# A change to a kernel

A Trainium2 kernel in raw Bass. Each change is traced through the code before it is run; then its result is given, and at the end why.

## The inputs

From the reference program:

~~~python
kernel_name = 'mk_flamingo_gated_d1_seqx_r8_8b3bd0'
~~~

The reference program's inputs, by name, type and shape:

~~~text
x: float32 [2, 256, 256]
ctx_512: float32 [2, 512, 64]
g_xattn: float32 [1]
g_ffn: float32 [1]
L0_xattn_Wq: float32 [256, 256]
L0_xattn_Wkv_expand: float32 [512, 64]
L0_xattn_Wout: float32 [256, 256]
L0_ffn_router_weight: float32 [64, 256]
L0_ffn_gate_up_proj: float32 [64, 256, 192]
L0_ffn_down_proj: float32 [64, 96, 256]
~~~

## The kernel

This version passes the check below. Parts that the changes do not touch are left out, as marked.

~~~python
from contextlib import ExitStack
import concourse.bass as bass
from concourse import mybir
ALU = mybir.AluOpType
ACT = mybir.ActivationFunctionType
AX = mybir.AxisListType
F32 = mybir.dt.float32
BF16 = mybir.dt.bfloat16
F16 = mybir.dt.float16
F32R = mybir.dt.float32r
U32 = mybir.dt.uint32
P = 128
B, S, H = 2, 256, 256
NH, HD, L = 16, 16, 64
E, I, TOPK, CAP = 64, 96, 8, 128
TILES = B * S // P
QT = S // P
KC = H // P
HP = 32
GROUPS = NH * HD // P
QUADS = B * NH // 4
RESERVED = 32
EPS = 1e-5
BIG = 1e30
WORK = 4352
XW = H + E
Y_RING = 4
XE_RING = 5
XE_SEMS = 8
EARLY = 50
SHARED = 2
GATHERED = TILES - SHARED
NO_TOKEN = TILES * P
NO_ROW = EARLY * CAP
CHUNK = 4
ROUTES = ((0, 1), (2,), (3,))
ROWS = GATHERED * TOPK
RANKS = TILES * TOPK
SINGLES = 8
FAR = 1024
MAGIC = float(3 << 22)
NOT_CHOSEN = -1e30
RANK_CHUNKS = 2
LEAD = 5
GAIN = 6
ROWS_FROM = EARLY + 4
def flamingo_moe(nc, x, ctx_kv, g_xattn, g_ffn, wq, wkv, wout, router, gate_up, down, out):
    with ExitStack() as stack:
        def sb(name, shape, dt=F32):
            return stack.enter_context(nc.sbuf_tensor(name, shape, dt))
        def sem(name):
            return stack.enter_context(nc.semaphore(name))
        scores = stack.enter_context(nc.psum_tensor("scores", [P, 4, 512], F32))
        bank = [scores[:, j, :] for j in range(4)]
        bank += [stack.enter_context(nc.psum_tensor(f"bank{i}", [P, 512], F32)) for i in range(4, 8)]
        xn2_dram = nc.dram_tensor("xn2_dram", (TILES * P + 1, XW), F32, kind="Internal").ap()
        ye_dram = nc.dram_tensor("ye_dram", (EARLY * CAP + 1, H), F32, kind="Internal").ap()
        gate_w = sb("gate_w", [P, E, KC * 2 * I])
        down_all = sb("down_all", [P, E, H])
        x_sb = sb("x_sb", [P, TILES, H])
        xn = sb("xn", [P, TILES, H])
        ident = sb("ident", [P, P])
# ... lines 63 to 67 left out
        earlier = sb("earlier", [P, P], BF16)
# ... lines 69 to 76 left out
        tgates = sb("tgates", [P, 2])
# ... lines 78 to 85 left out
        share = sb("share", [P, TILES])
# ... lines 87 to 95 left out
        work = sb("work", [P, WORK])
        def carver(tensor, words):
            used = [0]
            def take(n, dt=F32, parts=P):
                a = tensor[0:parts, used[0]:used[0] + n]
                used[0] += n
                assert used[0] <= words
                return a if dt == F32 else a.bitcast(dt)
            return take
# ... lines 105 to 141 left out
        rp = take(TILES * E).rearrange("p (t e) -> p t e", t=TILES)
# ... lines 143 to 151 left out
        def used_up(word):
            return (word - 1) // (KC * 2 * I) + 1
        def xe_of(e):
            if e < XE_RING:
                return xe[:, e, :], 0
            if e < XE_SEMS:
                at = (e - XE_RING) * XW
                return xn[:].rearrange("p t h -> p (t h)")[:, at:at + XW], 0
            at = (e - XE_SEMS) * XW
            return used_gates[:, at:at + XW], used_up(at + XW)
        def weight_of(e):
            return xe_of(e)[0][:, H + e:H + e + 1]
        def row_of(c):
            at = (E - XE_SEMS) * XW + c * H
            return used_gates[:, at:at + H], used_up(at + H)
        def y_bank(e):
            return bank[0 if e % 2 else 2]
        x_in = [sem(f"x_in{b}") for b in range(B)]
        wq_in, ctx_in, wkv_in, wout_in, router_in, gates_in = (
            sem(n) for n in ("wq_in", "ctx_in", "wkv_in", "wout_in", "router_in", "gates_in"))
        gate_w_in, gate_w_late_in, down_w_in = sem("gate_w_in"), sem("gate_w_late_in"), sem("down_w_in")
        ident_built, eps_built, consts, warm_built = sem("ident_built"), sem("eps_built"), sem("consts"), sem("warm_built")
        parity_built, v_zeroed, k_act, k_dve = sem("parity_built"), sem("v_zeroed"), sem("k_act"), sem("k_dve")
        wkv_turned, ctx_turned, wq_turned, router_turned, wout_turned, xn_turned = (
            sem(n) for n in ("wkv_turned", "ctx_turned", "wq_turned", "router_turned", "wout_turned", "xn_turned"))
        wqT_done, wkvT_done, ctxT_done, woT_done, rT_done = (
            sem(n) for n in ("wqT_done", "wkvT_done", "ctxT_done", "woT_done", "rT_done"))
        xn_done, xnT_act, xnT_dve = sem("xn_done"), sem("xnT_act"), sem("xnT_dve")
        var_done, log_done, rstd_done = sem("var_done"), sem("log_done"), sem("rstd_done")
        k_mm, v_mm, v_done = sem("k_mm"), sem("v_mm"), sem("v_done")
# ... lines 182 to 185 left out
        attT_done, projected, x1_done = (sem(n) for n in ("attT_done", "projected", "x1_done"))
# ... lines 187 to 189 left out
        top_done, logits_exped, selected, counted, placed, weighted = (
            sem(n) for n in ("top_done", "logits_exped", "selected", "counted", "placed", "weighted"))
# ... lines 192 to 195 left out
        xe_in = [sem(f"xe_in{i}") for i in range(XE_SEMS)]
        xe_turned, xeT_done, gu_mm, silu_done, hid_done, hid_turned, hT_done, y_mm, y_done = (
            sem(n) for n in ("xe_turned", "xeT_done", "gu_mm", "silu_done", "hid_done", "hid_turned",
                             "hT_done", "y_mm", "y_done"))
        y_out = [sem(f"y_out{i}") for i in range(Y_RING)]
        y_high_done, y_low_done, scatter_done, scattered = (
            sem(n) for n in ("y_high_done", "y_low_done", "scatter_done", "scattered"))
        zero_built, zero_stored = sem("zero_built"), sem("zero_stored")
        row_in = [sem(f"row_in{c}") for c in range(ROWS)]
        out_done, stored = sem("out_done"), sem("stored")
        dve_step = sem("dve_step")
        n_consts = [0]
        x_tiles = x.rearrange("b (t p) h -> p (b t) h", p=P)
        out_tiles = out.rearrange("b (t p) h -> p (b t) h", p=P)
        def quad_of(i):
            return i // 4, i % 4 // 2, i % 2
        def turned_tops_in(i):
            return bank[4 if i == 0 else 7 if i < QUADS - 1 else 0]
        def logits_of(t):
            return (bank[7][:, 0:E], bank[7][:, E:2 * E], bank[5][:, 0:E], bank[6][:, 0:E])[t]
        def counts_of(n):
            a = (bank[1][:, 0:2 * E], bank[3][:, 2 * P:2 * P + E], bank[4][:, 2 * P:2 * P + E])[n]
            return a.rearrange("p (t e) -> p t e", e=E)
        def projected_in(n):
            return (bank[7], bank[7], bank[2])[n]
        def turned_in(n):
            return (bank[7], bank[3], bank[4])[n]
        def tiles_of(n):
            return slice(ROUTES[n][0], ROUTES[n][-1] + 1)
        def halves(b):
            return b[:].rearrange("p (g t) -> p g t", g=GROUPS)
        block = stack.enter_context(nc.Block())
        @block.sync
        def _(sp):
            def load_x(b):
                sp.dma_start(x_sb[:, QT * b:QT * b + QT, :], x_tiles[:, QT * b:QT * b + QT, :]).then_inc(x_in[b], 16)
            load_x(0)
            sp.dma_start(wq_sb, wq.rearrange("(o p) i -> p o i", p=P)).then_inc(wq_in, 16)
            load_x(1)
            sp.dma_start(wout_sb, wout.rearrange("(o p) i -> p o i", p=P)).then_inc(wout_in, 16)
            sp.dma_start(router_sb, router).then_inc(router_in, 16)
            sp.wait_ge(x_in[0], 16)
            sp.wait_ge(wkv_in, 16)
            sp.wait_ge(ctx_in, 32)
            sp.wait_ge(wq_in, 16)
            sp.wait_ge(x_in[1], 16)
            def load_gate(e, signal):
                sp.dma_start(gate_w[:, e:e + CHUNK, :].rearrange("p e (c f) -> p e c f", c=KC),
                             gate_up[e:e + CHUNK].rearrange("e (c p) f -> p e c f", c=KC)).then_inc(signal, 16)
            for e in range(0, E, CHUNK):
                if e < RESERVED:
                    load_gate(e, gate_w_in)
                sp.dma_start(down_w[:, e:e + CHUNK, :],
                             down[e:e + CHUNK].rearrange("e i h -> i e h")).then_inc(down_w_in, 16)
            sp.wait_ge(zero_built, 1)
            sp.dma_start(xn2_dram[NO_TOKEN:NO_TOKEN + 1, :], zero_row).then_inc(zero_stored, 16)
            sp.dma_start(ye_dram[NO_ROW:NO_ROW + 1, :], zero_row[:, 0:H]).then_inc(zero_stored, 16)
            def store_weights(n):
                sp.wait_ge(weighted, n + 1)
                tiles = tiles_of(n)
                sp.dma_start(xn2_dram[tiles.start * P:tiles.stop * P, H:XW].rearrange("(t p) e -> p t e", p=P),
                             rp[:, tiles, :]).then_inc(xn2_stored, 16)
            store_weights(0)
            for t in range(QT, TILES):
                sp.wait_ge(xn2_done, t + 1)
                sp.dma_start(xn2_dram[t * P:t * P + P, 0:H], xn[:, t, :]).then_inc(xn2_stored, 16)
            store_weights(1)
            store_weights(2)
            late = RESERVED
            for e in range(EARLY):
                sp.wait_ge(y_done, e + 1)
                sp.dma_start(ye_dram[e * CAP:e * CAP + CAP, :], y_sb[e % Y_RING]).then_inc(y_out[e % Y_RING], 16)
                if e % 2 == 0 and late < E:
                    if late == E - RANK_CHUNKS * CHUNK:
                        sp.wait_ge(all_slots, 1)
                    load_gate(late, gate_w_late_in)
                    late += CHUNK
            for t in range(TILES):
                sp.wait_ge(out_done, t + 1)
                sp.dma_start(out_tiles[:, t, :], xn[:, t, :]).then_inc(stored, 16)
            sp.wait_ge(stored, 16 * TILES)
            sp.wait_ge(gate_w_late_in, 16 * ((E - RESERVED) // CHUNK))
        @block.gpsimd
        def _(pool):
            def const(ins):
                n_consts[0] += 1
                ins.then_inc(consts, 1)
            pool.dma_start(gates[:, 0:1], g_xattn.partition_broadcast(P)).then_inc(gates_in, 16)
            pool.dma_start(gates[:, 1:2], g_ffn.partition_broadcast(P)).then_inc(gates_in, 16)
            pool.memset(ident[:], 0.0).then_inc(ident_built, 1)
            pool.wait_ge(ident_built, 1)
            pool.affine_select(out=ident[:], in_=ident[:], compare_op=ALU.not_equal, fill=1.0, base=0,
# ... lines 288 to 303 left out
            def count_up(out, pattern, base, per_partition):
                const(pool.iota(out, pattern=pattern, base=base, channel_multiplier=per_partition,
                                allow_small_or_imprecise_dtypes=True))
# ... lines 307 to 315 left out
            def causal_probs(i):
                for p in range(2):
                    pool.wait_ge(exped, 4 * i + 2 * p + 2)
                    for c in (0, 2):
                        part = probT[i % 2][:, 2 * p:2 * p + 2, c * P:c * P + P]
                        pool.affine_select(out=part, in_=part, compare_op=ALU.is_ge, fill=0.0, base=0,
                                           pattern=[[0, 2], [1, P]], channel_multiplier=-1).then_inc(causal, 1)
            for i in range(QUADS):
                causal_probs(i)
            for t in ROUTES[0]:
                pool.wait_ge(xn2_done, t + 1)
                pool.dma_start(xn2_dram[t * P:t * P + P, 0:H], xn[:, t, :]).then_inc(xn2_first_stored, 16)
            pool.wait_ge(zero_stored, 32)
            pool.wait_ge(xn2_first_stored, 16 * QT)
            pool.wait_ge(xn2_stored, 16 * (QT + len(ROUTES)))
            last_token, last_row = pool.to_reg(NO_TOKEN), pool.to_reg(NO_ROW)
            for e in range(E):
# ... lines 333 to 339 left out
                if e >= SINGLES:
                    pool.wait_ge(gu_mm, max(free_after, e - LEAD - (e - SINGLES) // GAIN))
                pool.indirect_dma_start(
                    out=rows, out_offset=None, in_=xn2_dram,
                    in_offset=bass.IndirectOffsetOnAxis(ap=slot_token[:, e:e + 1], axis=0),
                    bounds_check=last_token, oob_is_err=False).then_inc(xe_in[e % XE_SEMS], 16)
            for r in range(Y_RING):
                pool.wait_ge(y_out[r], 16 * len(range(r, EARLY, Y_RING)))
            pool.wait_ge(rows_ready, 1)
            for c in range(ROWS):
                rows, free_after = row_of(c)
                pool.wait_ge(gu_mm, max(free_after, min(E, ROWS_FROM + 2 * c // 3)))
                pool.indirect_dma_start(
                    out=rows, out_offset=None, in_=ye_dram,
                    in_offset=bass.IndirectOffsetOnAxis(ap=row8[:, c:c + 1], axis=0),
                    bounds_check=last_row, oob_is_err=False).then_inc(row_in[c], 16)
        @block.tensor
        def _(pe):
            def turn_blocks(pairs, signal):
                for src, d in pairs:
                    k, m = src.shape
                    last = nc.tensor.transpose(d, src, ident[0:k, 0:k])
                last.then_inc(signal, 1)
            def stay_warm(b, times):
                for _ in range(times):
                    nc.tensor.matmul(b[:], warm[:], warm[:].unsqueeze(1).broadcast_to([P, 4, P]), start=True, stop=True)
            def keys(g, b):
                nc.tensor.matmul(bank[5 + b][:, g * S:g * S + S], wkvT[:, g * P:g * P + P], ctxT[:, b * S:b * S + S],
                                 start=True, stop=True).then_inc(k_mm, 1)
            def values_in(b, into):
                for t in range(QT):
                    last = nc.tensor.matmul(into[:, t * H:t * H + H], ctxT[:, (QT * b + t) * P:(QT * b + t + 1) * P],
                                            wkvT[:, H:2 * H], start=True, stop=True)
                last.then_inc(v_mm, 1)
            def queries(g, b, into):
                for k in range(KC):
                    last = nc.tensor.matmul(into, wqT[:, k, g * P:g * P + P], xnT[:, k, b * S:b * S + S],
                                            start=(k == 0), stop=(k == KC - 1))
                last.then_inc(q_mm, 1)
            def turn_xn(b, k, into):
                turn_blocks([(xn[:, QT * b + t, k * P:k * P + P], into[:, t * P:t * P + P]) for t in range(QT)], xn_turned)
# ... lines 381 to 395 left out
            def turn_tops(i):
                pe.wait_ge(topped, 2 * i + 2)
                turn_blocks([(tops[:, i % 2, t, :], turned_tops_in(i)[:, t * P:t * P + P]) for t in range(QT)], tops_turned)
# ... lines 399 to 426 left out
            def project(n):
                pe.wait_ge(attT_done, GROUPS * (1 if n == 0 else B))
                for c, t in enumerate(ROUTES[n]):
                    for g in range(GROUPS):
                        last = nc.tensor.matmul(projected_in(n)[:, c * H:c * H + H], attT[:, g, t % QT * P:t % QT * P + P],
                                                woT[:, g, :], start=(g == 0), stop=(g == GROUPS - 1))
                last.then_inc(projected, 1)
            def turn_xn2(n):
                pe.wait_ge(xn2_done, ROUTES[n][-1] + 1)
                turn_blocks([(xn[:, t, k * P:k * P + P], turned_in(n)[:, (c * KC + k) * P:(c * KC + k + 1) * P])
                             for c, t in enumerate(ROUTES[n]) for k in range(KC)], xn2_turned)
            def logits(n):
                pe.wait_ge(xn2T_done, n + 1)
                for t in ROUTES[n]:
                    for k in range(KC):
                        last = nc.tensor.matmul(logits_of(t), xn2T[:, t % QT, k, :], rT[:, k, :],
                                                start=(k == 0), stop=(k == KC - 1))
                last.then_inc(logits_done, 1)
            def count(n):
                pe.wait_ge(selected, n + 1)
                for c, t in enumerate(ROUTES[n]):
                    for q in range(t + 1):
                        last = nc.tensor.matmul(counts_of(n)[:, c, :], earlier[:] if q == t else ones[:],
                                                rselb[:, q, :], start=(q == 0), stop=(q == t))
                last.then_inc(counted, 1)
# ... lines 452 to 550 left out
            stay_warm(bank[3], 6)
            project(1)
            project(2)
            pe.wait_ge(exped, 4 * QUADS)
            stay_warm(bank[5], 6)
            turn_xn2(1)
            logits(1)
            turn_xn2(2)
            logits(2)
            pe.wait_ge(x1_done, len(ROUTES))
            stay_warm(bank[2], 2)
            for n in (1, 2):
                count(n)
            pe.wait_ge(gate_w_in, 16 * (RESERVED // CHUNK))
            pe.wait_ge(down_w_in, 16 * (E // CHUNK))
            def find_slots(e):
                pe.wait_ge(onehot_done, e + 1)
                if e:
                    pe.wait_ge(slots_done, e)
                for t in range(TILES):
                    last = nc.tensor.matmul(bank[0][:, 0:1], onehot[e % 2][:, t, :], ids16[:, t:t + 1],
                                            start=(t == 0), stop=(t == TILES - 1))
                last.then_inc(slots_mm, 1)
            def find_ranked(t):
                pe.wait_ge(ranked_done, t + 1)
                for k in range(TOPK):
                    r = t * TOPK + k
                    last = nc.tensor.matmul(bank[7][:, TILES * E:TILES * E + E], rank_place[t][:, k, :],
                                            rank_expert[:, r, :], start=(r == 0), stop=(r == RANKS - 1))
                last.then_inc(ranked_mm, 1)
            def turn_rows(e):
                pe.wait_ge(xe_in[e % XE_SEMS], 16 * (e // XE_SEMS) + 16)
                if e:
                    pe.wait_ge(xeT_done, e)
                rows = xe_of(e)[0][:, 0:H].rearrange("s (c p) -> s c p", c=KC)
                for c in range(KC):
                    last = nc.tensor.transpose(bank[1][:, c * P:c * P + P], rows[:, c, :], ident[:])
                last.then_inc(xe_turned, 1)
            def gate_up_of(e):
                if e == RESERVED:
                    pe.wait_ge(gate_w_late_in, 16 * ((E - RESERVED) // CHUNK))
                pe.wait_ge(xeT_done, e + 1)
                if e >= 2:
                    pe.wait_ge(hid_done, e - 1)
                for c in range(KC):
                    last = nc.tensor.matmul(bank[3 + e % 2][:, 0:2 * I], xeT[e % 2][:, c, :],
                                            gate_w[:, e, c * 2 * I:(c + 1) * 2 * I], start=(c == 0), stop=(c == KC - 1))
                last.then_inc(gu_mm, 1)
            def scatter_of(e):
                pe.wait_ge(scatter_done, e + 1)
                pe.wait_ge(y_high_done, e + 1)
                pe.wait_ge(y_low_done, e + 1)
                for t in range(SHARED if e < EARLY else TILES):
                    first = e == (0 if t < SHARED else EARLY)
                    for part in (0, 1):
                        last = nc.tensor.matmul(bank[6 + t // 2][:, t % 2 * H:t % 2 * H + H],
                                                scatter[e % 2][:, t * P:t * P + P], (y_high, y_low)[part][e % 2][:],
                                                start=(first and t % 2 == 0 and part == 0),
                                                stop=(e == E - 1 and part == 1), skip_group_check=True)
                last.then_inc(scattered, 1)
            def down_of(e):
                pe.wait_ge(hT_done, e + 1)
                if e >= 2:
                    pe.wait_ge(y_done, e - 1)
                elif e == 1:
                    pe.wait_ge(slots_done, SINGLES)
                nc.tensor.matmul(y_bank(e)[:, 0:H], hT[e % 2], down_w[:, e, :], start=True, stop=True).then_inc(y_mm, 1)
            def turn_hidden(e):
                pe.wait_ge(hid_done, e + 1)
                if e:
                    pe.wait_ge(hT_done, e)
                nc.tensor.transpose(bank[5][0:I, 0:P], hid[e % 2], ident[:]).then_inc(hid_turned, 1)
            for e in range(SINGLES - 2):
                find_slots(e)
                stay_warm(bank[4], 2)
            stay_warm(bank[4], 6)
            for s in range(-1, E + 4):
                if s + 1 < E and s:
                    turn_rows(s + 1)
                if 0 <= s < E:
                    gate_up_of(s)
                if s == 0:
                    turn_rows(s + 1)
                if s in (0, 1):
                    find_slots(SINGLES - 2 + s)
                if s == 1:
                    find_ranked(0)
                    find_ranked(1)
                elif s in (3, 4):
                    find_ranked(s - 1)
                if 0 <= s - 4:
                    if s - 4 == EARLY:
                        pe.wait_ge(all_slots, 1)
                    scatter_of(s - 4)
                if 0 <= s - 2 < E:
                    down_of(s - 2)
                if 0 <= s - 1 < E:
                    turn_hidden(s - 1)
        @block.scalar
        def _(act):
            copy = nc.scalar.copy
            act.dma_start(wkv_sb, wkv.rearrange("(p r) l -> p r l", r=4)).then_inc(wkv_in, 16)
            for b in range(B):
                act.dma_start(ctx_sb[:, QT * b:QT * b + QT, :],
                              ctx_kv[b, 0:S, :].rearrange("(p t) l -> p t l", t=QT)).then_inc(ctx_in, 16)
            nc.scalar.preload_act_table_set("natural_log_exp_and_others")
            def spread(n, tiles):
                act.wait_ge(eps_built, 1)
                act.wait_ge(var_done, n + 1)
                nc.scalar.activation(logvar[:, tiles], mv[:, tiles, 1], ACT.Ln, bias=eps[:]).then_inc(log_done, 1)
                act.wait_ge(log_done, n + 1)
                nc.scalar.activation(rstd[:, tiles], logvar[:, tiles], ACT.Exp, scale=-0.5).then_inc(rstd_done, 1)
            def keys(y, b):
                nc.scalar.activation(kT[:, y, :, b * S:b * S + S], halves(bank[5 + b]), ACT.Identity,
                                     bias=minus_one[:, y:y + 1], scale=parity[:, y:y + 1]).then_inc(k_act, 1)
            def keep_values(b, a):
                v_in = a[:].rearrange("p (t h d) -> p t h d", t=QT, d=HD)
                for y in range(2):
                    copy(v_sb[:, QT * b:QT * b + QT, y::2, y * HD:y * HD + HD], v_in[:, :, y::2, :]).then_inc(v_done, 1)
            def queries(y, b, into, a):
                nc.scalar.activation(into, a, ACT.Copy, scale=parity[:, y:y + 1]).then_inc(q_act, 1)
            act.wait_ge(wkv_turned, 1)
            copy(wkvT, bank[6][0:L, :]).then_inc(wkvT_done, 1)
            act.wait_ge(ctx_turned, 1)
            copy(ctxT, bank[7][0:L, :]).then_inc(ctxT_done, 1)
            spread(0, slice(0, QT))
            act.wait_ge(wq_turned, 1)
# ... lines 678 to 682 left out
            act.wait_ge(xn_turned, 2)
            copy(xnT[:, 1, 0:S], bank[1][:, 0:S]).then_inc(xnT_act, 1)
            spread(1, slice(QT, TILES))
            act.wait_ge(q_dve, 1)
# ... lines 687 to 694 left out
            def exps(i, p):
                if i >= 2 and p == 0:
                    act.wait_ge(pv_done, i - 1)
                for j in (2 * p, 2 * p + 1):
                    act.wait_ge(scored_again, 4 * i + j + 1)
                    nc.scalar.activation(probT[i % 2][:, j, :], bank[4 + j % 2][:, 0:3 * P], ACT.Exp).then_inc(exped, 1)
            def invert_sums(pair):
                act.wait_ge(pv_done, 2 * pair + 2)
                if pair:
                    act.wait_ge(attT_done, pair)
                nc.scalar.activation(rden, bank[6][:, S:2 * S], ACT.Ln).then_inc(den_logged, 1)
                act.wait_ge(den_logged, pair + 1)
                nc.scalar.activation(rden, rden, ACT.Exp, scale=-1.0).then_inc(rden_done, 1)
            def keep_xn2T(n):
                act.wait_ge(xn2_turned, n + 1)
                tiles = slice(0, QT) if n == 0 else slice(n - 1, n)
                wide = len(ROUTES[n]) * KC * P
                copy(xn2T[:, tiles].rearrange("p t k n -> p (t k n)"), turned_in(n)[:, 0:wide]).then_inc(xn2T_done, 1)
            def exp_logits(n):
                act.wait_ge(top_done, n + 1)
                for t in ROUTES[n]:
                    nc.scalar.activation(exp8[:, t, :], top[:, t, :], ACT.Exp, bias=negtop[:, t:t + 1],
                                         accum_out=sum8[:, t:t + 1])
                act.wait_ge(selected, n + 1)
                for t in ROUTES[n]:
                    nc.scalar.activation(rp[:, t, :], logits_of(t), ACT.Exp,
                                         bias=negtop[:, t:t + 1]).then_inc(logits_exped, 1)
            for i in range(QUADS):
# ... lines 723 to 727 left out
                if i == 0:
                    act.wait_ge(xn_turned, 4)
                    copy(xnT[:, :, S:2 * S], halves(bank[7])).then_inc(xnT_act, 1)
                elif i == 1:
                    act.wait_ge(q_mm, 4)
# ... lines 733 to 737 left out
                elif i == 3:
                    act.wait_ge(wout_turned, 1)
                    copy(woT.rearrange("p g n -> p (g n)"), bank[7][:]).then_inc(woT_done, 1)
                    act.wait_ge(gates_in, 32)
                    nc.scalar.activation(tgates[:], gates[:], ACT.Exp, scale=2.0).then_inc(gates_exped, 1)
                elif i == 4:
                    act.wait_ge(router_turned, 1)
                    copy(rT[:].rearrange("p k n -> p (k n)"), bank[7][:, 0:KC * E]).then_inc(rT_done, 1)
                elif i == 6:
                    keep_xn2T(0)
# ... lines 748 to 759 left out
            for s in range(-1, E + 3):
                if s + 1 < E:
                    e = s + 1
                    act.wait_ge(xe_turned, e + 1)
                    if e >= 2:
                        act.wait_ge(gu_mm, e - 1)
                    copy(xeT[e % 2].rearrange("p k t -> p (k t)"), bank[1][:, 0:KC * P]).then_inc(xeT_done, 1)
                if 0 <= s < E:
                    e = s
                    act.wait_ge(gu_mm, e + 1)
                    if e >= 2:
                        act.wait_ge(hid_done, e - 1)
                    nc.scalar.activation(sil[e % 2], bank[3 + e % 2][:, 0:I], ACT.Silu).then_inc(silu_done, 1)
                if 0 <= s - 2 < E:
                    e = s - 2
                    act.wait_ge(y_mm, e + 1)
                    if e >= Y_RING:
                        act.wait_ge(y_low_done, e - Y_RING + 1)
                        act.wait_ge(y_out[e % Y_RING], 16 * min(e // Y_RING, len(range(e % Y_RING, EARLY, Y_RING))))
                    nc.scalar.activation(y_sb[e % Y_RING], y_bank(e)[:, 0:H], ACT.Copy,
                                         scale=weight_of(e)).then_inc(y_done, 1)
                if 0 <= s - 1 < E:
                    e = s - 1
                    act.wait_ge(hid_turned, e + 1)
                    if e >= 2:
                        act.wait_ge(y_mm, e - 1)
                    copy(hT[e % 2], bank[5][0:I, 0:P]).then_inc(hT_done, 1)
        @block.vector
        def _(dve):
            v = nc.vector
            steps = [0]
            def then(ins):
                steps[0] += 1
                ins.then_inc(dve_step, 1)
                dve.wait_ge(dve_step, steps[0])
            v.memset(warm[:], 1.0).then_inc(warm_built, 1)
            v.memset(parity[:, 0:1], 0.0)
# ... lines 797 to 807 left out
            v.memset(v_sb.rearrange("p t h w -> p (t h w)"), 0.0).then_inc(v_zeroed, 1)
            def moments(tiles):
                for t in tiles:
                    last = v.bn_stats(stats[:, t, :], x_sb[:, t, :])
                then(last)
                for t in tiles:
                    last = v.bn_aggr(mv[:, t, :], stats[:, t, :])
                last.then_inc(var_done, 1)
            def normalise(n, tiles, signal):
                dve.wait_ge(rstd_done, n + 1)
                for t in tiles:
                    v.tensor_scalar(xn[:, t, :], x_sb[:, t, :], mv[:, t, 0:1], rstd[:, t:t + 1],
                                    ALU.subtract, ALU.mult).then_inc(signal, 1)
            def tops_of(i, t):
                y = i % 2
                return tops[:, y, t, HD * (1 - y)::HP]
            def find_tops(i):
                if i >= 2:
                    dve.wait_ge(tops_turned, i - 1)
                dve.wait_ge(scored, 4 * i + 4)
                v.tensor_reduce(tops_of(i, 0), scores[:, :, 0:P], AX.X, ALU.max).then_inc(topped, 1)
                v.tensor_reduce(tops_of(i, 1), scores[:, :, P:3 * P], AX.X, ALU.max).then_inc(topped, 1)
            def shift(i):
                b, g, y = quad_of(i)
                dve.wait_ge(tops_turned, i + 1)
                if i >= 2:
                    dve.wait_ge(scored_again, 4 * i - 4)
                v.tensor_tensor(shifted[i % 2], turned_tops_in(i)[:, 0:S], qT[:, y, g, b * S:b * S + S], ALU.add).then_inc(shifted_done, 1)
            def normalise_values(pair):
                dve.wait_ge(rden_done, pair + 1)
                if pair >= GROUPS:
                    dve.wait_ge(projected, 1)
                v.tensor_tensor(attT[:, pair % GROUPS, :], bank[6][:, 0:S], rden, ALU.mult).then_inc(attT_done, 1)
            dve.wait_ge(x_in[0], 16)
            moments(range(QT))
# ... lines 843 to 848 left out
            def queries(g, a):
                v.tensor_scalar(qT[:, 0, g, 0:S], a, parity[:, 0:1], None, ALU.mult).then_inc(q_dve, 1)
            def keys(y, b):
                v.tensor_scalar(kT[:, y, :, b * S:b * S + S], halves(bank[5 + b]), parity[:, y:y + 1],
                                minus_one[:, y:y + 1], ALU.mult, ALU.add).then_inc(k_dve, 1)
            dve.wait_ge(k_act, 1)
            keys(1, 0)
# ... lines 856 to 861 left out
            def open_gates():
                dve.wait_ge(gates_exped, 1)
                then(v.tensor_scalar(tgates[:], tgates[:], 1.0, None, ALU.add))
                then(v.reciprocal(tgates[:], tgates[:]))
                v.tensor_scalar(tgates[:], tgates[:], -2.0, 1.0, ALU.mult, ALU.add).then_inc(tanh_done, 1)
            def residual(n):
                dve.wait_ge(tanh_done, 1)
                dve.wait_ge(projected, n + 1)
                for c, t in enumerate(ROUTES[n]):
                    last = v.scalar_tensor_tensor(out=x_sb[:, t, :], in0=projected_in(n)[:, c * H:c * H + H],
                                                  scalar=tgates[:, 0:1], in1=x_sb[:, t, :], op0=ALU.mult, op1=ALU.add)
                last.then_inc(x1_done, 1)
            def spread_of(n):
                dve.wait_ge(x1_done, n + 1)
                moments(ROUTES[n])
            def choose(n):
                dve.wait_ge(logits_done, n + 1)
                tiles = tiles_of(n)
                for t in ROUTES[n]:
                    last = v.max(top[:, t, :], logits_of(t))
                then(last)
                v.tensor_scalar(negtop[:, tiles], top[:, tiles, 0], -1.0, None, ALU.mult).then_inc(top_done, 1)
                for t in ROUTES[n]:
                    last = v.match_replace(rp2[:, t, :], top[:, t, :], logits_of(t), NOT_CHOSEN)
                then(last)
                v.tensor_scalar(rselb[:, tiles, :], rp2[:, tiles, :], NOT_CHOSEN, None, ALU.is_le).then_inc(selected, 1)
            def weigh(n):
                tiles = tiles_of(n)
                dve.wait_ge(logits_exped, tiles.stop)
                then(v.reciprocal(share[:, tiles], sum8[:, tiles]))
                then(v.tensor_scalar(share[:, tiles], share[:, tiles], tgates[:, 1:2], None, ALU.mult))
                v.tensor_tensor(rp[:, tiles, :], rp[:, tiles, :],
                                share[:, tiles].unsqueeze(2).broadcast_to([P, len(ROUTES[n]), E]),
                                ALU.mult).then_inc(weighted, 1)
            def count_far(n):
                tiles = tiles_of(n)
                dve.wait_ge(selected, n + 1)
                then(v.tensor_tensor(far[:, tiles, :], rselb[:, tiles, :],
                                     expert_far[:].unsqueeze(1).broadcast_to([P, len(ROUTES[n]), E]), ALU.mult))
            def place(n):
                tiles = tiles_of(n)
                dve.wait_ge(counted, n + 1)
                v.scalar_tensor_tensor(out=place1[:, tiles, :], in0=counts_of(n), scalar=1.0, in1=rselb[:, tiles, :],
                                       op0=ALU.add, op1=ALU.mult).then_inc(placed, 1)
            def rank_experts(b):
                tiles, ranks = slice(QT * b, QT * b + QT), slice(QT * b * TOPK, QT * (b + 1) * TOPK)
                dve.wait_ge(placed, 1 if b == 0 else len(ROUTES))
                then(v.tensor_tensor(far[:, tiles, :], far[:, tiles, :], place1[:, tiles, :], ALU.subtract))
                for t in range(QT * b, QT * b + QT):
                    last = v.max(far8[:, t * TOPK:t * TOPK + TOPK], far[:, t, :])
                then(last)
                then(v.tensor_scalar(up8[:, ranks], far8[:, ranks], 1.0 / FAR, 0.2495, ALU.mult, ALU.add))
                then(v.tensor_scalar(up8[:, ranks], up8[:, ranks], MAGIC, -MAGIC, ALU.add, ALU.add))
                then(v.scalar_tensor_tensor(out=place8[:, ranks], in0=up8[:, ranks], scalar=float(FAR),
                                            in1=far8[:, ranks], op0=ALU.mult, op1=ALU.subtract))
            def mark_experts(b, part):
                t = QT * b + part
                ranks = slice(t * TOPK, t * TOPK + TOPK)
                then(v.tensor_tensor(rank_expert[:, ranks, :], expert_up[:].unsqueeze(1).broadcast_to([P, TOPK, E]),
                                     up8[:, ranks].unsqueeze(2).broadcast_to([P, TOPK, E]), ALU.is_equal))
                then(v.tensor_scalar(rank_expert[:, ranks, :], rank_expert[:, ranks, :], ids[:, t:t + 1], None, ALU.mult))
            def mark_places(t):
                v.tensor_tensor(rank_place[t], slot1[:].unsqueeze(1).broadcast_to([P, TOPK, CAP]),
                                place8[:, t * TOPK:t * TOPK + TOPK].unsqueeze(2).broadcast_to([P, TOPK, CAP]),
                                ALU.is_equal).then_inc(ranked_done, 1)
            def read_ranked():
                dve.wait_ge(ranked_mm, TILES)
                v.tensor_scalar(slot_token[:, SINGLES:E], bank[7][:, TILES * E + SINGLES:TILES * E + E],
                                float(NO_TOKEN), None, ALU.add).then_inc(all_slots, 1)
            def find_rows():
                up, place_in = up8[:, SHARED * TOPK:RANKS], place8[:, SHARED * TOPK:RANKS]
                past, row = past8[:, 0:ROWS], far8[:, SHARED * TOPK:RANKS]
                v.tensor_scalar(past, place_in, float(CAP), float(NO_ROW), ALU.is_gt, ALU.mult)
                then(v.scalar_tensor_tensor(out=row, in0=up, scalar=-float(CAP), in1=place_in, op0=ALU.mult, op1=ALU.add))
                then(v.scalar_tensor_tensor(out=row, in0=row, scalar=float(E * CAP - 1), in1=past,
                                            op0=ALU.add, op1=ALU.max))
                v.tensor_scalar(row8[:], row, float(NO_ROW), None, ALU.min).then_inc(rows_ready, 1)
            def add_row(c):
                t = SHARED + c // TOPK
                dve.wait_ge(row_in[c], 16)
                then(v.tensor_tensor(x_sb[:, t, :], x_sb[:, t, :], row_of(c)[0], ALU.add))
            for i in range(QUADS):
# ... lines 944 to 958 left out
                if i == 7:
                    dve.wait_ge(consts, n_consts[0])
                    choose(0)
                    count_far(0)
                    place(0)
                    weigh(0)
                    rank_experts(0)
                    mark_experts(0, 0)
                    mark_experts(0, 1)
                    mark_places(0)
                    mark_places(1)
            normalise_values(QUADS // 2 - 1)
            residual(1)
            spread_of(1)
            residual(2)
            normalise(3, ROUTES[1], xn2_done)
            spread_of(2)
            normalise(4, ROUTES[2], xn2_done)
            choose(1)
            place(1)
            choose(2)
            weigh(1)
            place(2)
            weigh(2)
            def mark_slots(e):
                if e >= 2:
                    dve.wait_ge(slots_mm, e - 1)
                for t in range(TILES):
                    last = v.tensor_scalar(onehot[e % 2][:, t, :], slot1[:], place1[:, t, e:e + 1], None, ALU.is_equal)
                last.then_inc(onehot_done, 1)
            def read_slots(e):
                dve.wait_ge(slots_mm, e + 1)
                v.tensor_scalar(slot_token[:, e:e + 1], bank[0][:, 0:1], float(NO_TOKEN), None,
                                ALU.add).then_inc(slots_done, 1)
            dve.wait_ge(placed, len(ROUTES))
            def hide(e):
                dve.wait_ge(silu_done, e + 1)
                if e >= 2:
                    dve.wait_ge(hid_turned, e - 1)
                v.tensor_tensor(hid[e % 2], sil[e % 2], bank[3 + e % 2][:, I:2 * I], ALU.mult).then_inc(hid_done, 1)
            for e in range(SINGLES - 1):
                mark_slots(e)
                if e == 0 or 2 <= e < SINGLES - 1:
                    read_slots(max(e - 1, 0))
            hide(0)
            read_slots(SINGLES - 2)
            mark_slots(SINGLES - 1)
            for n in (1, 2):
                count_far(n)
            rank_experts(1)
            for s in range(1, E + 3):
                if s < E:
                    hide(s)
                if s == 1:
                    read_slots(SINGLES - 1)
                    for part in range(QT):
                        mark_experts(1, part)
                elif s in (2, 3):
                    mark_places(s)
                elif s == 4:
                    read_ranked()
                elif s == 12:
                    find_rows()
                if 0 <= s - 2 < E:
                    e = s - 2
                    if e >= 2:
                        dve.wait_ge(scattered, e - 1)
                    wide = SHARED * P if e < EARLY else TILES * P
                    v.tensor_scalar(scatter[e % 2][:, 0:wide], tokens[:, 0:wide], slot_token[:, e:e + 1], None,
                                    ALU.is_equal).then_inc(scatter_done, 1)
                    dve.wait_ge(y_done, e + 1)
                    v.tensor_copy(y_high[e % 2][:], y_sb[e % Y_RING]).then_inc(y_high_done, 1)
                    dve.wait_ge(y_high_done, e + 1)
                    v.tensor_tensor(y_low[e % 2][:], y_sb[e % Y_RING], y_high[e % 2][:].bitcast(F32),
                                    ALU.subtract).then_inc(y_low_done, 1)
                for c in range(ROWS):
                    if s == min(E + 2, ROWS_FROM + 2 * c // 3 + 3):
                        add_row(c)
            dve.wait_ge(scattered, E)
            for t in range(TILES):
                v.tensor_tensor(xn[:, t, :], bank[6 + t // 2][:, t % 2 * H:t % 2 * H + H], x_sb[:, t, :],
                                ALU.add).then_inc(out_done, 1)
_INS = ['x', 'ctx_512', 'g_xattn', 'g_ffn', 'L0_xattn_Wq', 'L0_xattn_Wkv_expand', 'L0_xattn_Wout',
        'L0_ffn_router_weight', 'L0_ffn_gate_up_proj', 'L0_ffn_down_proj']
_OUTS = [((B, S, H), 'float32')]
def kernel(**inputs):
    import numpy as _np
    import concourse.bacc as _bacc
    from concourse import mybir as _mybir
    from concourse.bass_utils import run_bass_kernel_spmd as _run
    nc = _bacc.Bacc("TRN2", target_bir_lowering=False, num_devices=1)
    arrays, args = {}, []
    for name in _INS:
        a = _np.ascontiguousarray(inputs[name])
        arrays[f"in_{name}_dram"] = a
        args.append(nc.dram_tensor(f"in_{name}_dram", a.shape, _mybir.dt.from_np(a.dtype), kind="ExternalInput").ap())
    for i, (shape, dtype) in enumerate(_OUTS):
        dt = _mybir.dt.from_np(_np.dtype(dtype))
        args.append(nc.dram_tensor(f"out_{i}_dram", shape, dt, kind="ExternalOutput").ap())
# ... lines 1058 to 1062 left out
~~~

## The check

Each version is built for the chip and then run in the instruction-level simulator with its race detector on. The run must end, and the outputs must be finite and agree with the reference within bounds. A version can fail by a data race, a semaphore race, a deadlock, NaN or inf, wrong values, a read of memory that it has not written, or a refusal by the build. The simulator fills memory that was never written with NaN and refuses most reads of bytes that still belong to an earlier tile.

## Change 1, to the kernel above

~~~diff
--- before.py
+++ after.py
@@ -36,14 +36,15 @@
 ROUTES = ((0, 1), (2,), (3,))
 ROWS = GATHERED * TOPK
 RANKS = TILES * TOPK
-SINGLES = 8
+SINGLES = 9
 FAR = 1024
 MAGIC = float(3 << 22)
 NOT_CHOSEN = -1e30
 RANK_CHUNKS = 2
 LEAD = 5
 GAIN = 6
-ROWS_FROM = EARLY + 4
+LATE_FROM = 8
+ROWS_FROM = EARLY + 3
 def flamingo_moe(nc, x, ctx_kv, g_xattn, g_ffn, wq, wkv, wout, router, gate_up, down, out):
     with ExitStack() as stack:
         def sb(name, shape, dt=F32):
@@ -169,7 +170,8 @@
         x_in = [sem(f"x_in{b}") for b in range(B)]
         wq_in, ctx_in, wkv_in, wout_in, router_in, gates_in = (
             sem(n) for n in ("wq_in", "ctx_in", "wkv_in", "wout_in", "router_in", "gates_in"))
-        gate_w_in, gate_w_late_in, down_w_in = sem("gate_w_in"), sem("gate_w_late_in"), sem("down_w_in")
+        gate_w_in, down_w_in = sem("gate_w_in"), sem("down_w_in")
+        gate_w_late_in = [sem(f"gate_w_late_in{c}") for c in range((E - RESERVED) // CHUNK)]
         ident_built, eps_built, consts, warm_built = sem("ident_built"), sem("eps_built"), sem("consts"), sem("warm_built")
         parity_built, v_zeroed, k_act, k_dve = sem("parity_built"), sem("v_zeroed"), sem("k_act"), sem("k_dve")
         wkv_turned, ctx_turned, wq_turned, router_turned, wout_turned, xn_turned = (
@@ -202,7 +204,7 @@
             sem(n) for n in ("y_high_done", "y_low_done", "scatter_done", "scattered"))
         zero_built, zero_stored = sem("zero_built"), sem("zero_stored")
         row_in = [sem(f"row_in{c}") for c in range(ROWS)]
-        out_done, stored = sem("out_done"), sem("stored")
+        shared_done, out_act, out_dve, stored = sem("shared_done"), sem("out_act"), sem("out_dve"), sem("stored")
         dve_step = sem("dve_step")
         n_consts = [0]
         x_tiles = x.rearrange("b (t p) h -> p (b t) h", p=P)
@@ -212,7 +214,7 @@
         def turned_tops_in(i):
             return bank[4 if i == 0 else 7 if i < QUADS - 1 else 0]
         def logits_of(t):
-            return (bank[7][:, 0:E], bank[7][:, E:2 * E], bank[5][:, 0:E], bank[6][:, 0:E])[t]
+            return (bank[7][:, 0:E], bank[7][:, E:2 * E], bank[5][:, 0:E], bank[2][:, 0:E])[t]
         def counts_of(n):
             a = (bank[1][:, 0:2 * E], bank[3][:, 2 * P:2 * P + E], bank[4][:, 2 * P:2 * P + E])[n]
             return a.rearrange("p (t e) -> p t e", e=E)
@@ -265,16 +267,16 @@
             for e in range(EARLY):
                 sp.wait_ge(y_done, e + 1)
                 sp.dma_start(ye_dram[e * CAP:e * CAP + CAP, :], y_sb[e % Y_RING]).then_inc(y_out[e % Y_RING], 16)
-                if e % 2 == 0 and late < E:
+                if e >= LATE_FROM and e % CHUNK == 0 and late < E:
                     if late == E - RANK_CHUNKS * CHUNK:
                         sp.wait_ge(all_slots, 1)
-                    load_gate(late, gate_w_late_in)
+                    load_gate(late, gate_w_late_in[(late - RESERVED) // CHUNK])
                     late += CHUNK
-            for t in range(TILES):
-                sp.wait_ge(out_done, t + 1)
-                sp.dma_start(out_tiles[:, t, :], xn[:, t, :]).then_inc(stored, 16)
+            sp.wait_ge(out_act, 1)
+            sp.dma_start(out_tiles[:, 0, :], xn[:, 0, :]).then_inc(stored, 16)
+            sp.wait_ge(out_dve, 1)
+            sp.dma_start(out_tiles[:, SHARED, :], xn[:, SHARED, :]).then_inc(stored, 16)
             sp.wait_ge(stored, 16 * TILES)
-            sp.wait_ge(gate_w_late_in, 16 * ((E - RESERVED) // CHUNK))
         @block.gpsimd
         def _(pool):
             def const(ins):
@@ -348,7 +350,7 @@
             pool.wait_ge(rows_ready, 1)
             for c in range(ROWS):
                 rows, free_after = row_of(c)
-                pool.wait_ge(gu_mm, max(free_after, min(E, ROWS_FROM + 2 * c // 3)))
+                pool.wait_ge(gu_mm, max(free_after, ROWS_FROM + 4 * c // 7))
                 pool.indirect_dma_start(
                     out=rows, out_offset=None, in_=ye_dram,
                     in_offset=bass.IndirectOffsetOnAxis(ap=row8[:, c:c + 1], axis=0),
@@ -557,10 +559,11 @@
             logits(1)
             turn_xn2(2)
             logits(2)
-            pe.wait_ge(x1_done, len(ROUTES))
-            stay_warm(bank[2], 2)
             for n in (1, 2):
                 count(n)
+            for t in range(SHARED):
+                nc.tensor.matmul(bank[6][:, t * H:t * H + H], ident[:], x_sb[:, t, :], start=(t == 0), stop=False,
+                                 skip_group_check=True)
             pe.wait_ge(gate_w_in, 16 * (RESERVED // CHUNK))
             pe.wait_ge(down_w_in, 16 * (E // CHUNK))
             def find_slots(e):
@@ -587,8 +590,8 @@
                     last = nc.tensor.transpose(bank[1][:, c * P:c * P + P], rows[:, c, :], ident[:])
                 last.then_inc(xe_turned, 1)
             def gate_up_of(e):
-                if e == RESERVED:
-                    pe.wait_ge(gate_w_late_in, 16 * ((E - RESERVED) // CHUNK))
+                if e >= RESERVED and e % CHUNK == 0:
+                    pe.wait_ge(gate_w_late_in[(e - RESERVED) // CHUNK], 16)
                 pe.wait_ge(xeT_done, e + 1)
                 if e >= 2:
                     pe.wait_ge(hid_done, e - 1)
@@ -601,12 +604,14 @@
                 pe.wait_ge(y_high_done, e + 1)
                 pe.wait_ge(y_low_done, e + 1)
                 for t in range(SHARED if e < EARLY else TILES):
-                    first = e == (0 if t < SHARED else EARLY)
+                    first = t >= SHARED and e == EARLY
                     for part in (0, 1):
                         last = nc.tensor.matmul(bank[6 + t // 2][:, t % 2 * H:t % 2 * H + H],
                                                 scatter[e % 2][:, t * P:t * P + P], (y_high, y_low)[part][e % 2][:],
                                                 start=(first and t % 2 == 0 and part == 0),
                                                 stop=(e == E - 1 and part == 1), skip_group_check=True)
+                    if e == E - 1 and t == SHARED - 1:
+                        last.then_inc(shared_done, 1)
                 last.then_inc(scattered, 1)
             def down_of(e):
                 pe.wait_ge(hT_done, e + 1)
@@ -620,10 +625,10 @@
                 if e:
                     pe.wait_ge(hT_done, e)
                 nc.tensor.transpose(bank[5][0:I, 0:P], hid[e % 2], ident[:]).then_inc(hid_turned, 1)
+            stay_warm(bank[0], 5)
             for e in range(SINGLES - 2):
                 find_slots(e)
                 stay_warm(bank[4], 2)
-            stay_warm(bank[4], 6)
             for s in range(-1, E + 4):
                 if s + 1 < E and s:
                     turn_rows(s + 1)
@@ -636,9 +641,9 @@
                 if s == 1:
                     find_ranked(0)
                     find_ranked(1)
-                elif s in (3, 4):
-                    find_ranked(s - 1)
-                if 0 <= s - 4:
+                elif s in (5, 6):
+                    find_ranked(s - 3)
+                if 0 <= s - 4 and s < E:
                     if s - 4 == EARLY:
                         pe.wait_ge(all_slots, 1)
                     scatter_of(s - 4)
@@ -646,6 +651,8 @@
                     down_of(s - 2)
                 if 0 <= s - 1 < E:
                     turn_hidden(s - 1)
+                if s >= E:
+                    scatter_of(s - 4)
         @block.scalar
         def _(act):
             copy = nc.scalar.copy
@@ -784,6 +791,13 @@
                     if e >= 2:
                         act.wait_ge(y_mm, e - 1)
                     copy(hT[e % 2], bank[5][0:I, 0:P]).then_inc(hT_done, 1)
+            act.wait_ge(shared_done, 1)
+            for t in range(SHARED):
+                copy(xn[:, t, :], bank[6][:, t * H:t * H + H]).then_inc(out_act, 1)
+            act.wait_ge(out_act, 2)
+            act.dma_start(out_tiles[:, 1, :], xn[:, 1, :]).then_inc(stored, 16)
+            act.wait_ge(out_dve, 2)
+            act.dma_start(out_tiles[:, SHARED + 1, :], xn[:, SHARED + 1, :]).then_inc(stored, 16)
         @block.vector
         def _(dve):
             v = nc.vector
@@ -889,10 +903,9 @@
                 tiles = tiles_of(n)
                 dve.wait_ge(logits_exped, tiles.stop)
                 then(v.reciprocal(share[:, tiles], sum8[:, tiles]))
-                then(v.tensor_scalar(share[:, tiles], share[:, tiles], tgates[:, 1:2], None, ALU.mult))
-                v.tensor_tensor(rp[:, tiles, :], rp[:, tiles, :],
-                                share[:, tiles].unsqueeze(2).broadcast_to([P, len(ROUTES[n]), E]),
-                                ALU.mult).then_inc(weighted, 1)
+                for t in ROUTES[n]:
+                    last = v.tensor_scalar(rp[:, t, :], rp[:, t, :], share[:, t:t + 1], tgates[:, 1:2], ALU.mult, ALU.mult)
+                last.then_inc(weighted, 1)
             def count_far(n):
                 tiles = tiles_of(n)
                 dve.wait_ge(selected, n + 1)
@@ -965,8 +978,6 @@
                     rank_experts(0)
                     mark_experts(0, 0)
                     mark_experts(0, 1)
-                    mark_places(0)
-                    mark_places(1)
             normalise_values(QUADS // 2 - 1)
             residual(1)
             spread_of(1)
@@ -975,11 +986,10 @@
             spread_of(2)
             normalise(4, ROUTES[2], xn2_done)
             choose(1)
-            place(1)
             choose(2)
-            weigh(1)
-            place(2)
-            weigh(2)
+            for n in (1, 2):
+                place(n)
+                weigh(n)
             def mark_slots(e):
                 if e >= 2:
                     dve.wait_ge(slots_mm, e - 1)
@@ -1000,6 +1010,8 @@
                 mark_slots(e)
                 if e == 0 or 2 <= e < SINGLES - 1:
                     read_slots(max(e - 1, 0))
+            mark_places(0)
+            mark_places(1)
             hide(0)
             read_slots(SINGLES - 2)
             mark_slots(SINGLES - 1)
@@ -1011,11 +1023,11 @@
                     hide(s)
                 if s == 1:
                     read_slots(SINGLES - 1)
-                    for part in range(QT):
-                        mark_experts(1, part)
-                elif s in (2, 3):
-                    mark_places(s)
-                elif s == 4:
+                if s in (1, 2):
+                    mark_experts(1, s - 1)
+                elif s in (3, 4):
+                    mark_places(s - 1)
+                elif s == 6:
                     read_ranked()
                 elif s == 12:
                     find_rows()
@@ -1032,12 +1044,12 @@
                     v.tensor_tensor(y_low[e % 2][:], y_sb[e % Y_RING], y_high[e % 2][:].bitcast(F32),
                                     ALU.subtract).then_inc(y_low_done, 1)
                 for c in range(ROWS):
-                    if s == min(E + 2, ROWS_FROM + 2 * c // 3 + 3):
+                    if s == (ROWS_FROM + 4 * c // 7 + 3 if c < ROWS - 2 else E + 1):
                         add_row(c)
             dve.wait_ge(scattered, E)
-            for t in range(TILES):
+            for t in range(SHARED, TILES):
                 v.tensor_tensor(xn[:, t, :], bank[6 + t // 2][:, t % 2 * H:t % 2 * H + H], x_sb[:, t, :],
-                                ALU.add).then_inc(out_done, 1)
+                                ALU.add).then_inc(out_dve, 1)
 _INS = ['x', 'ctx_512', 'g_xattn', 'g_ffn', 'L0_xattn_Wq', 'L0_xattn_Wkv_expand', 'L0_xattn_Wout',
         'L0_ffn_router_weight', 'L0_ffn_gate_up_proj', 'L0_ffn_down_proj']
 _OUTS = [((B, S, H), 'float32')]
~~~

### Trace

1. Hunks in diff order.
 - Constants: `SINGLES` 8→9, `LATE_FROM = 8`, `ROWS_FROM` 54→53.
 - `gate_w_late_in` becomes 8 semaphores. `out_done` becomes `shared_done`, `out_act`, `out_dve`.
 - `logits_of(3)` moves from bank 6 to bank 2.
 - Sync: late loads at e = 8, 12, ..., two output stores, final late wait removed.
 - Pool: row gather threshold `ROWS_FROM + 4 * c // 7`.
 - PE: `x1_done` wait and bank 2 warmers removed, identity matmuls seed bank 6, per-chunk gate waits, `first` changed, `shared_done`, warmers on bank 0, `find_ranked(2)`/`(3)` at s = 5, 6, scatter after down and turn for s >= E.
 - ACT: copies bank 6 to `xn` tiles 0 and 1, two stores.
 - DVE: `weigh` rewritten, `mark_places(0)`/`(1)` moved, place/weigh order, rank steps spread over s = 1..6, `add_row` schedule, final add only for tiles 2 and 3.

2. `SINGLES = 9`, slots handshake. PE runs `find_slots(0..6)`, then 7 at s = 0 and 8 at s = 1. DVE runs `mark_slots(0..7)`; reads are 0 at e = 0, none at e = 1, 1 at e = 2, ..., 6 at e = 7. Then come `read_slots(7)`, `mark_slots(8)`, and `read_slots(8)` at s = 1. Each slot is marked and read once. `find_slots(8)` needs `onehot_done` 9 and `slots_done` 8, both issued by DVE before `hide(1)`. `read_slots(7)` follows `hide(0)`, which needs `gate_up_of(0)`, and PE issues that before `find_slots(7)`. No cycle. `down_of(1)` writes bank 0 after `slots_done >= 9`, so the last bank 0 read is covered.

3. Does gather 8 lose its guard? `if e >= SINGLES` now skips the `gu_mm` wait for e = 8. Its destination is `used_gates` words 0..319 (XW = 320), with `free_after` = 319//384+1 = 1. The Pool's slot wait is in left-out lines 333 to 339. The printed facts are that column 8 of `slot_token` is written only by `read_slots(8)`, which follows `hide(1)` and so `gu_mm` 2. Any wait that orders the gather behind its own index therefore also orders it behind expert 0's gates and behind the `turn_rows(0)` wait on `xe_in[0]`. For e = 9 the threshold is max(2, 4) = 4; for e = 63 it is max(47, 49) = 49. The lead 5+(e-9)//6 is never greater than the old 5+(e-8)//6. This closes on the printed data path, with the index wait unseen.

4. Ranked path. `mark_places(0)`, `(1)` come before `hide(0)`; PE wants them at s = 1. `mark_experts(1, 0)` at s = 1 fills t = 2, the next at s = 2 fills t = 3, and `mark_places(2)`, `(3)` run at s = 3, 4. PE consumes at s = 5, 6. DVE at s = 5 waits `scattered >= 2` from `scatter_of(1)` at PE s = 5, which follows `find_ranked(2)`, whose `ranked_done` 3 came at DVE s = 3. `read_ranked` at s = 6 needs `ranked_mm` 4 from PE s = 6, which needs `ranked_done` 4 from DVE s = 4. `turn_rows(9)`, the first to need ranked tokens, is at PE s = 8, past s = 6. Bank 7 columns 256..319 are not written by anything else until EARLY, which waits `all_slots`.

5. Late loads. e = 8, 12, ..., 36 give late = 32, ..., 60: eight chunks, all before EARLY = 50. `all_slots` is waited at e = 32 (late = 56). Every load is later than before, so old scratch in that region (layout left out) is released no earlier; the rank work now ends at DVE s = 6 and the first load needs `y_done` 9, which needs `hide(8)` at DVE s = 8. PE waits chunk (e-32)//4 at e = 32, ..., 60. The last load needs `y_done` 37, far before expert 60. One semaphore per DMA, each waited at 16; the removed end wait is replaced by PE's eight.

6. Bank 2 for `logits_of(3)`. Earlier content is `project(2)`, read by `residual(2)`. `logits(2)` waits `xn2T_done` 3, behind `xn2_done` 4, which DVE signals after `residual(2)`. The reader ACT waits `selected` 3, so it does not meet DVE's reads in the same bank. The next writer, `down_of(0)`, waits `hT_done` 1, which lies after the ACT exponentials and DVE's `hide(0)`. Closed. The removed `x1_done` wait guarded the removed bank 2 warmers.

7. Seed matmuls. `x_sb` tiles 0, 1 hold `residual(0)` output; DVE waited `x1_done` in `spread_of(0)`, and PE has since waited `selected` 3. `add_row` touches only t >= 2. Operands are fp32 in SBUF, 256 columns, within one bank. Bank 6's last readers, ACT `Ln` and `normalise_values(3)`, precede `attT_done` 4, waited in `project(1)`. Flags: t = 0 has start and clears the whole bank's bits; t = 1 finds them clear and overwrites. The Trainium skill's page "PSUM — Partial Sum Buffer" states both behaviours. The scatters then use start=False for t < 2 at e = 0, so they add. If `first` had remained true at e = 0 the seed would be lost; it is now `t >= SHARED and e == EARLY`. Bank 7 still gets start at t = 2. No other write reaches bank 6 between.

8. Warmers on bank 0. The last older use visible is `turned_tops_in(7)`, read by `shift(7)`. That read precedes the attention end that PE has waited for through `exped` and `attT_done`. Warmers on bank 4 still follow `find_slots(0)`, whose `onehot_done` comes after `placed`, so counts in bank 4 are already read.

9. Tail of PE. s = 64: `down_of(62)`, `turn_hidden(63)`, `scatter_of(60)`. `turn_hidden(63)` needs `hid_done` 64 from DVE s = 63, before which DVE at s = 62 waits `scattered` 59 (PE s = 62). `down_of(62)` needs `hT_done` 63 from ACT s = 63, which needs `y_mm` 62 from PE s = 63. DVE s = 64 waits `scattered` 61 from PE s = 64. s = 65: `down_of(63)`, `scatter_of(61)`; s = 66 and 67 finish 62 and 63. No cycle; all 64 scatters run once.

10. Rows. ROWS = 16. Thresholds are c = 0: max(48, 53) = 53; c = 10: max(54, 58) = 58; c = 15: max(58, 61) = 61, all at most 64. `add_row` is at s = 56 for c = 0, 63 for c = 13 and 65 for c = 14, 15, inside 1..66. Each c occurs once and each gather's threshold lies behind the DVE's s. The `y_out` totals need `y_done` 50, reached near s = 51.

11. `weigh`: `tensor_scalar` with two fp32 [P, 1] scalars, rp·share·tgate, the same product. The reciprocal is fenced by `then`. The Trainium skill's "VectorE: DVE Perf Modes" page requires equal dtypes for two [P, 1] scalars, and both are fp32. Order: `choose(2)` needs `logits(2)`, which PE issues before `count(1)`, so `place(1)` after `choose(2)` does not block it.

12. Outputs. `shared_done` is attached at e = 63, t = 1; `last` is then rebound, so `scattered` goes on t = 3. ACT reads bank 6 while PE writes bank 7, then DVE reads bank 7: different banks. Overwriting `xn` tiles 0, 1 follows the uses of gathers 5 and 6 there. DVE's tiles 2, 3 follow `scattered` 64. Stores: tiles 0 and 2 on sync, 1 and 3 on ACT, 4·16 = 64 on `stored`, with a single wait on the total. `out_act` and `out_dve` each have one producer engine.

13. Weighing. No fault found. The riskiest access is the seed in bank 6, closed by `first = t >= SHARED and e == EARLY` and by moving `logits_of(3)` to bank 2. The residual doubt is gather 8's wait and the hidden layout. A pass is expected.

Verdict before the run: it passes the check (chance of passing: 87 in 100).

### Result

The version passed the check. It also gave the right result on a Trainium2 chip.

## Why change 1 passed

A near version failed with a data race:

~~~text
PsumBankConflict: PSUM bank conflict (core 0): DVE READ(bank4) and the earlier PE WRITE(bank4) both use PSUM bank 4, partitions 0-31, and nothing orders them: the earlier instruction is PE instruction #430 and engine DVE is only synchronized with PE instructions through #423.
Prior Instruction I-1118 :  PE Matmult out=[dt.float32@bank4_set:[[512, 128], [1, 512]]] in=[dt.bfloat16@warm_set:[[128, 128], [0, 4], [1, 128]], dt.bfloat16@warm_set:[[128, 128], [1, 128]]] start_tensor_calc=True stop_tensor_calc=True tile_size=(128, 128) tile_position=(0, 0) 
[cut]
~~~

From that version to this one:

~~~diff
--- before.py
+++ after.py
@@ -626,5 +626,5 @@
                     pe.wait_ge(hT_done, e)
                 nc.tensor.transpose(bank[5][0:I, 0:P], hid[e % 2], ident[:]).then_inc(hid_turned, 1)
-            stay_warm(bank[4], 5)
+            stay_warm(bank[0], 5)
             for e in range(SINGLES - 2):
                 find_slots(e)
~~~

The easy place to break is bank 4 just after routing. `count(2)` writes `counts_of(2)` there, and `place(2)` on DVE reads it after `dve.wait_ge(counted, n + 1)`, that is `counted` 3. That wait orders the read behind the count only, not behind PE's later instructions. The two `ident` seed matmuls carry no wait that `place(2)` satisfies, and the waits on `gate_w_in` and `down_w_in` concern only weight loads, so the first `stay_warm` may run before or during the read. This version sends it to bank 0: `stay_warm(bank[0], 5)`.

The near version differed only in `stay_warm(bank[4], 5)`. Its message shows a PE matmul of `warm` into bank 4, PE #430, while DVE is synchronised only through #423. The reader is likely `place(2)` and #423 likely the last count matmul; the message as cut names neither.

The remaining `stay_warm(bank[4], 2)` is safe. It follows `find_slots(0)`, which waits for `onehot_done` 1, and DVE signals that only after `dve.wait_ge(placed, len(ROUTES))`. Bank 0 is free because PE has waited `pe.wait_ge(exped, 4 * QUADS)`, behind the last reads of the scores and turned tops.

The rule comes from the message and from the Trainium skill's PSUM page: two engines need an ordering per bank and quadrant, whatever the columns.

The trace in hindsight. The forecast was right. Step 8 decided this place: it put the warmers left on bank 4 behind `onehot_done` and `placed`, and tested bank 0's older readers. It did not say why the early group must avoid bank 4, and step 13 named the bank 6 seed as riskiest instead; the near run points to the warmers.

Step 5 is false in "the rank work now ends at DVE s = 6": `find_rows`, which reads `up8` and `place8`, runs at s = 12.

Steps 3 and 5 rested partly on left-out lines: the Pool's wait before gather 8, and the scratch layout. The pass settles both for the simulator, and the run on a Trainium2 chip gave the right result.

To carry over. When PE warm-up matmuls are added or moved, list which engine may still be reading the chosen PSUM bank, and find a PE wait that proves the read finished; a wait in the reader for the earlier write does not hold PE back.
